# Moving the first hidden row's correction sum onto the TensorEngine, with `slot_a` as its home, and recounting the semaphores around it

A Trainium2 kernel in raw Bass, reviewed for correctness before it was run.

## The reference

~~~python
import numpy as np
import jax
import jax.numpy as jnp
def _softmax(x, axis=-1):
    return jax.nn.softmax(x, axis=axis)
def _gelu(x):
    return jax.nn.gelu(x, approximate=True)
def _silu(x):
    return jax.nn.silu(x)
def _sigmoid(x):
    return jax.nn.sigmoid(x)
def _layernorm(x, axis=-1, eps=1e-05):
    m = jnp.mean(x, axis=axis, keepdims=True)
    v = jnp.var(x, axis=axis, keepdims=True)
    return (x - m) / jnp.sqrt(v + eps)
def _scatter_add(tgt, idx, src, axis=0):
    return tgt.at[idx].add(src)
def _segment_sum(src, seg, n):
    return jax.ops.segment_sum(src, seg, n)
kernel_name = 'mk_flamingo_gated_d1_seqx_r4_a30753'
def setup_inputs(seed: int=0):
    np.random.seed(seed)
    _w = jnp.asarray
    def _rec_inputs():
        import jax
        import jax.numpy as jnp
        _rk = jax.random.key(seed)
        x = -0.0005207 + 1.001 * jax.random.normal(jax.random.fold_in(_rk, 1), (32, 256, 256), jnp.float32)
        _lenS = 256 - jax.random.randint(jax.random.fold_in(_rk, 7), (32,), 0, max(1, 256 // 4) + 1, jnp.int32)
        _lenS2 = 256 - jax.random.randint(jax.random.fold_in(_rk, 8), (32,), 0, max(1, 256 // 4) + 1, jnp.int32)
        _ctx_1024P = jax.random.normal(jax.random.fold_in(_rk, 11), (32, 16, 256), jnp.float32)
        _ctx_1024c = jax.random.dirichlet(jax.random.fold_in(_rk, 511), 0.3 * jnp.ones((16,), jnp.float32), (32, 256))
        _ctx_1024t = jnp.einsum('bsk,bkd->bsd', _ctx_1024c, _ctx_1024P)
        _ctx_1024t = _ctx_1024t * jax.lax.rsqrt(jnp.mean(jnp.square(_ctx_1024t)) + 1e-12) * 0.953939
        ctx_1024 = -5.72187e-05 + 0.999849 * (_ctx_1024t + 0.3 * jax.random.normal(jax.random.fold_in(_rk, 611), (32, 256, 256), jnp.float32))
        _g = jax.random.normal(jax.random.fold_in(_rk, 9001), (2, 1), jnp.float32)
        _g = jnp.sign(_g) * jnp.maximum(jnp.abs(_g), 1.0) + (_g == 0) * 1.0
        g_xattn = _g[0]
        g_ffn = _g[1]
        return (x, ctx_1024, g_xattn, g_ffn)
    x, ctx_1024, g_xattn, g_ffn = _rec_inputs()
    def _L0_xattn_setup():
        import jax, jax.numpy as jnp
        import numpy as np
        key = jax.random.key(seed)
        ks = jax.random.split(key, 5)
        b, n_q, n_kv = (16, 128, 1024)
        query_dim, context_dim, heads, dim_head = (256, 256, 16, 64)
        inner = heads * dim_head
        x = jax.random.normal(ks[0], (b, n_q, query_dim), dtype=jnp.float32)
        context = jax.random.normal(ks[1], (b, n_kv, context_dim), dtype=jnp.float32)
        Wq = jax.random.normal(ks[2], (query_dim, inner), dtype=jnp.float32) * query_dim ** (-0.5)
        Wkv = jax.random.normal(ks[3], (context_dim, 2 * inner), dtype=jnp.float32) * context_dim ** (-0.5)
        Wout = jax.random.normal(ks[4], (inner, query_dim), dtype=jnp.float32) * inner ** (-0.5)
        bout = jnp.zeros((query_dim,), dtype=jnp.float32)
        return {'x': x, 'context': context, 'Wq': Wq, 'Wkv': Wkv, 'Wout': Wout, 'bout': bout}
    _L0_xattn_all = _L0_xattn_setup()
    _L0_xattn_in = {k: v for k, v in _L0_xattn_all.items() if k in ('Wq', 'Wkv', 'Wout', 'bout')}
    del _L0_xattn_all
    def _L0_ffn_setup():
        import jax, jax.numpy as jnp
        import numpy as np
        LN_EPS = 1e-05
        def layernorm(x, g, b):
            mu = jnp.mean(x, axis=-1, keepdims=True)
            var = jnp.mean((x - mu) ** 2, axis=-1, keepdims=True)
            return (x - mu) * jax.lax.rsqrt(var + LN_EPS) * g + b
        def act_quant_fake(x):
            scale = 127.0 / jnp.clip(jnp.max(jnp.abs(x), axis=-1, keepdims=True), 1e-05)
            return jnp.clip(jnp.round(x * scale), -128.0, 127.0) / scale
        def weight_quant_fake(w):
            scale = 1.0 / jnp.clip(jnp.mean(jnp.abs(w)), 1e-05)
            return jnp.clip(jnp.round(w * scale), -1.0, 1.0) / scale
        def bitlinear(x, w, b):
            dqx = act_quant_fake(x)
            dqw = weight_quant_fake(w)
            return jnp.einsum('btd,hd->bth', dqx, dqw) + b
        key = jax.random.key(seed)
        ks = jax.random.split(key, 5)
        B, T, D, H = (8, 1024, 256, 1024)
        return {'x': jax.random.normal(ks[0], (B, T, D), dtype=jnp.float32), 'ln1_g': jnp.ones((D,), jnp.float32), 'ln1_b': jnp.zeros((D,), jnp.float32), 'w1': jax.random.normal(ks[1], (H, D), dtype=jnp.float32) * (1.0 / np.sqrt(D)), 'b1': jax.random.normal(ks[2], (H,), dtype=jnp.float32) * 0.02, 'ln2_g': jnp.ones((H,), jnp.float32), 'ln2_b': jnp.zeros((H,), jnp.float32), 'w2': jax.random.normal(ks[3], (D, H), dtype=jnp.float32) * (1.0 / np.sqrt(H)), 'b2': jax.random.normal(ks[4], (D,), jnp.float32) * 0.02}
    _L0_ffn_all = _L0_ffn_setup()
    _L0_ffn_in = {k: v for k, v in _L0_ffn_all.items() if k in ('ln1_g', 'ln1_b', 'w1', 'b1', 'ln2_g', 'ln2_b', 'w2', 'b2')}
    del _L0_ffn_all
    return {'x': x, 'ctx_1024': ctx_1024, 'g_xattn': g_xattn, 'g_ffn': g_ffn, 'L0_xattn_Wq': _L0_xattn_in['Wq'], 'L0_xattn_Wkv': _L0_xattn_in['Wkv'], 'L0_xattn_Wout': _L0_xattn_in['Wout'], 'L0_xattn_bout': _L0_xattn_in['bout'], 'L0_ffn_ln1_g': _L0_ffn_in['ln1_g'], 'L0_ffn_ln1_b': _L0_ffn_in['ln1_b'], 'L0_ffn_w1': _L0_ffn_in['w1'], 'L0_ffn_b1': _L0_ffn_in['b1'], 'L0_ffn_ln2_g': _L0_ffn_in['ln2_g'], 'L0_ffn_ln2_b': _L0_ffn_in['ln2_b'], 'L0_ffn_w2': _L0_ffn_in['w2'], 'L0_ffn_b2': _L0_ffn_in['b2']}
def reference(x, ctx_1024, g_xattn, g_ffn, L0_xattn_Wq, L0_xattn_Wkv, L0_xattn_Wout, L0_xattn_bout, L0_ffn_ln1_g, L0_ffn_ln1_b, L0_ffn_w1, L0_ffn_b1, L0_ffn_ln2_g, L0_ffn_ln2_b, L0_ffn_w2, L0_ffn_b2):
    import jax
    import jax.numpy as jnp
    def _L0_xattn_ref(x, context, Wq, Wkv, Wout, bout):
        import jax, jax.numpy as jnp
        import numpy as np
        heads, dim_head = (16, 64)
        b, n_q, _ = x.shape
        n_kv = context.shape[1]
        scale = dim_head ** (-0.5)
        q = x @ Wq
        kv = context @ Wkv
        k, v = jnp.split(kv, 2, axis=-1)
        def split_heads(t):
            bb, n, _ = t.shape
            return t.reshape(bb, n, heads, dim_head).transpose(0, 2, 1, 3)
        q, k, v = map(split_heads, (q, k, v))
        i_idx = jnp.arange(n_q)[:, None]
        j_idx = jnp.arange(n_kv)[None, :]
        mask = j_idx % n_q == i_idx
        sim = jnp.einsum('bhid,bhjd->bhij', q, k) * scale
        max_neg = -jnp.finfo(sim.dtype).max
        sim = jnp.where(mask[None, None, :, :], sim, max_neg)
        attn = jax.nn.softmax(sim, axis=-1)
        out = jnp.einsum('bhij,bhjd->bhid', attn, v)
        out = out.transpose(0, 2, 1, 3).reshape(b, n_q, heads * dim_head)
        return out @ Wout + bout
    def _L0_ffn_ref(x, ln1_g, ln1_b, w1, b1, ln2_g, ln2_b, w2, b2):
        import jax, jax.numpy as jnp
        import numpy as np
        LN_EPS = 1e-05
        def layernorm(x, g, b):
            mu = jnp.mean(x, axis=-1, keepdims=True)
            var = jnp.mean((x - mu) ** 2, axis=-1, keepdims=True)
            return (x - mu) * jax.lax.rsqrt(var + LN_EPS) * g + b
        def act_quant_fake(x):
            scale = 127.0 / jnp.clip(jnp.max(jnp.abs(x), axis=-1, keepdims=True), 1e-05)
            return jnp.clip(jnp.round(x * scale), -128.0, 127.0) / scale
        def weight_quant_fake(w):
            scale = 1.0 / jnp.clip(jnp.mean(jnp.abs(w)), 1e-05)
            return jnp.clip(jnp.round(w * scale), -1.0, 1.0) / scale
        def bitlinear(x, w, b):
            dqx = act_quant_fake(x)
            dqw = weight_quant_fake(w)
            return jnp.einsum('btd,hd->bth', dqx, dqw) + b
        h = layernorm(x, ln1_g, ln1_b)
        h = bitlinear(h, w1, b1)
        h = jax.nn.gelu(h, approximate=False)
        h = layernorm(h, ln2_g, ln2_b)
        h = bitlinear(h, w2, b2)
        return h
    x = x + jnp.tanh(g_xattn[0]) * _L0_xattn_ref(_layernorm(x, axis=-1), ctx_1024, L0_xattn_Wq, L0_xattn_Wkv, L0_xattn_Wout, L0_xattn_bout)
    x = x + jnp.tanh(g_ffn[0]) * _L0_ffn_ref(_layernorm(x, axis=-1), L0_ffn_ln1_g, L0_ffn_ln1_b, L0_ffn_w1, L0_ffn_b1, L0_ffn_ln2_g, L0_ffn_ln2_b, L0_ffn_w2, L0_ffn_b2)
    return x
_drawn_inputs = setup_inputs
def setup_inputs(seed=0):
    import zlib
    import numpy as np
    out = dict(_drawn_inputs(seed))
    spreads = {'L0_xattn_bout': (0.0, 0.1),
     'L0_ffn_ln1_g': (1.0, 0.2),
     'L0_ffn_ln1_b': (0.0, 0.1),
     'L0_ffn_ln2_g': (1.0, 0.2),
     'L0_ffn_ln2_b': (0.0, 0.1)}
    factors = {'L0_ffn_b1': 3.462, 'L0_ffn_b2': 4.375}
    for name, (base, spread) in spreads.items():
        noise = np.random.default_rng([zlib.crc32(name.encode()), seed]).standard_normal(out[name].shape)
        drawn = base * np.exp(spread * noise) if base else spread * noise
        out[name] = jnp.asarray(drawn.astype(out[name].dtype))
    for name, factor in factors.items():
        out[name] = (out[name] * factor).astype(out[name].dtype)
    return out
~~~

## The kernel before

This version passed the check below.

Parts that the change does not touch are left out, as marked.

~~~python
from contextlib import ExitStack
import concourse.bass as bass
from concourse import mybir
F32 = mybir.dt.float32
BF16 = mybir.dt.bfloat16
F16 = mybir.dt.float16
ALU = mybir.AluOpType
ACT = mybir.ActivationFunctionType
AX = mybir.AxisListType
P = 128
D = 256
H = 1024
KD = D // P
KH = H // P
T = 4
TOKENS = 32 * 256
S = TOKENS // (P * T)
LN_EPS = 1e-5
QEPS = 1e-5
QMAX = 127.0
ROUND = 1.5 * 2.0 ** 23
TINY = 2.0 ** -24
NPART = 3
NPROD = NPART * NPART
VEC = 4 * H // P
KINDS = 6
ROWS = 64
SETS = 6
# ... lines 29 to 33 left out
def block_kernel(nc, x, ctx_in, g_x, g_f, Wkv, Wout, bout, ln1_g, ln1_b, w1, b1, ln2_g, ln2_b, w2, b2,
# ... lines 35 to 38 left out
    parts_dram = nc.dram_tensor("split_vectors", (NPROD, 4 * H), BF16, kind="Internal").ap()
    stack = ExitStack()
    with stack:
        def sb(name, shape, dt=F32):
            return stack.enter_context(nc.sbuf_tensor(name, shape, dt))
        def sem(name):
            return stack.enter_context(nc.semaphore(name))
        ident_f = sb("ident_f", [P, P])
        ident_b = sb("ident_b", [P, P], BF16)
        ones_f = sb("ones_f", [P, P])
# ... lines 49 to 68 left out
        b1_rows = sb("b1_rows", [P, 2, H], BF16)
        ln2_rows = sb("ln2_rows", [P, 2, H], BF16)
        x_in = sb("x_in", [P, 2, T * D])
        c_in = sb("c_in", [P, 2, T * D])
# ... lines 73 to 80 left out
        y = sb("y", [P, 2, T, H])
        q2 = sb("q2", [P, T, H], F16)
        q2T = sb("q2T", [P, T, KH, P], F16)
        bn = sb("bn", [P, T, 6])
# ... lines 85 to 94 left out
        d1 = sb("d1", [P, 2, T])
        amax2 = sb("amax2", [P, T])
        amax2_g = sb("amax2_g", [P, T])
        amax2_inv = sb("amax2_inv", [P, T])
        s2 = sb("s2", [P, T])
        d2 = sb("d2", [P, 2, T])
        stat = sb("stat", [P, KINDS, T])
        rest = sb("rest", [P, T, KINDS])
        parts = sb("parts", [P, T, ROWS], BF16)
        rows = sb("rows", [P, 2, P], BF16)
        def lend(buffer, half, blocks):
            return buffer[:, 2 * half:2 * half + 2, :].rearrange("p t n -> p (t n)") \
                .rearrange("p (k n) -> p k n", k=blocks)
        wv_raw, wout_raw = lend(u, 0, KD), lend(u, 1, KH)
        w1_raw, w2_raw = lend(y[:, 1, :, :], 0, KH), lend(y[:, 1, :, :], 1, KD)
        wvT = lend(y[:, 0, :, :], 0, KH)
        slot_a, slot_b, slot_c = [stack.enter_context(nc.psum_tensor(n, [P, 1024], F32))
                                  for n in ("slot_a", "slot_b", "slot_c")]
        bank_q = stack.enter_context(nc.psum_tensor("bank_q", [P, 512], F32))
        bank_f = stack.enter_context(nc.psum_tensor("bank_f", [P, 512], F32))
# ... lines 115 to 126 left out
        wabs_done, wsum_done = sem("wabs_done"), sem("wsum_done")
        wscaled = sem("wscaled")
        wround_steps, wround_done = sem("wround_steps"), sem("wround_done")
        wT_done, wT_copied = sem("wT_done"), sem("wT_copied")
        x_loaded = [sem("x_loaded0"), sem("x_loaded1")]
        c_loaded = [sem("c_loaded0"), sem("c_loaded1")]
        stored = [sem("stored0"), sem("stored1")]
        q1T_in = sem("q1T_in")
        q2T_in = [sem(f"q2T_in{t}") for t in range(T)]
        ctxT_done, ctxT_copied = sem("ctxT_done"), sem("ctxT_copied")
        attn_done, x1_done = sem("attn_done"), sem("x1_done")
        bn_done, join_steps, var1_done = sem("bn_done"), sem("join_steps"), sem("var1_done")
        var2_done, rstd_done, std_done = sem("var2_done"), sem("rstd_done"), sem("std_done")
        split_steps = sem("split_steps")
        rows_done, rows_copied = sem("rows_done"), sem("rows_copied")
        gain1_done, shift1_done, h1_done = sem("gain1_done"), sem("shift1_done"), sem("h1_done")
        first_steps, first_ready = sem("first_steps"), sem("first_ready")
        q1_done = sem("q1_done")
        hid_done, gelu_done, square_done = sem("hid_done"), sem("gelu_done"), sem("square_done")
        gain2_done, corr_done, y_done = sem("gain2_done"), sem("corr_done"), sem("y_done")
        amax2_done = sem("amax2_done")
        second_steps, second_ready = sem("second_steps"), sem("second_ready")
        q2_done = sem("q2_done")
        ffn_done, final_done = sem("ffn_done"), sem("final_done")
        def second_count(k, pair):
            return k + 1 if k < S - 1 else k + 1 + pair
        bodies = range(-3, S + 2)
        def split_count(i):
            return 5 * (i + 2)
        block = stack.enter_context(nc.Block())
        @block.sync
        def _(sp):
            def load_context(k):
                wait(sp, ctxT_done, 2 * (k - 1))
                sp.dma_start(c_in[:, k % 2, :], c_v[k]).then_inc(c_loaded[k % 2], 16)
            def load_x(k):
                wait(sp, x1_done, 2 * (k - 1))
                sp.dma_start(x_in[:, k % 2, :], x_v[k]).then_inc(x_loaded[k % 2], 16)
            def turn_first(k):
                wait(sp, q1_done, k + 1)
                wait(sp, hid_done, T * k)
                sp.dma_start_transpose(q1T[:, :, :], q1[:, :, :].rearrange("p t d -> p (t d)")) \
                    .then_inc(q1T_in, 16)
            def turn_second(k, t):
                wait(sp, q2_done, T * k + t + 1)
                wait(sp, ffn_done, T * (k - 1) + t + 1)
                sp.dma_start_transpose(q2T[:, t, :, :], q2[:, t, :]).then_inc(q2T_in[t], 16)
            def store(k, h):
                cols = slice(h * T * D // 2, (h + 1) * T * D // 2)
                wait(sp, final_done, T * k + 2 * h + 2)
                sp.dma_start(o_v[k][:, cols],
# ... lines 178 to 193 left out
            for i in bodies:
# ... lines 195 to 199 left out
                if live(i - 3):
                    store(i - 3, 0)
                    store(i - 3, 1)
                if live(i + 4) and i + 4 > 1:
                    load_x(i + 4)
                if live(i + 5) and i + 5 > 1:
                    load_context(i + 5)
            store(S - 1, 0)
# ... lines 208 to 211 left out
        def _(pool):
            nc.gpsimd.memset(vec[:, :], 0.0).then_inc(vec_zero, 1)
            nc.gpsimd.memset(ident_f[:, :], 0.0).then_inc(consts, 1)
            nc.gpsimd.memset(ones_f[:, :], 1.0).then_inc(consts, 1)
            pool.wait_ge(consts, 2)
            nc.gpsimd.affine_select(out=ident_f[:, :], in_=ident_f[:, :], compare_op=ALU.not_equal,
                                    fill=1.0, base=0, pattern=[[-1, P]], channel_multiplier=1) \
                .then_inc(consts, 1)
            pool.wait_ge(consts, 3)
            nc.gpsimd.tensor_copy(ident_b[:, :], ident_f[:, :]).then_inc(consts, 1)
            nc.gpsimd.memset(ones_b[:, :], 1.0).then_inc(consts, 1)
            nc.gpsimd.memset(bout_rows[:, :], 0.0).then_inc(rows_zero, 1)
# ... lines 224 to 229 left out
            nc.gpsimd.memset(b1_rows[:, :, :].bitcast(F32), 0.0).then_inc(rows_zero, 1)
            nc.gpsimd.memset(ln2_rows[:, :, :].bitcast(F32), 0.0).then_inc(rows_zero, 1)
            pool.wait_ge(consts, 9)
            def body(i):
                def root(j):
                    wait(pool, var1_done, min(j + 2, S))
                    wait(pool, var2_done, j)
                    wait(pool, first_ready, min(j, S))
                    wait(pool, second_ready, j - 2)
                    nc.gpsimd.tensor_tensor(rstd[:, j % 2, :, :], var[:, :, :], half_neg[:, :, :],
                                            ALU.pow) \
                        .then_inc(rstd_done, 1)
                def gain_first(k):
                    wait(pool, x1_done, 2 * k + 2)
                    wait(pool, q1_done, k)
                    nc.gpsimd.tensor_tensor(
                        h1[:, :, :], x1[:, k % SETS, :, :],
                        g1_bc[:, :].unsqueeze(1).to_broadcast([P, T, D]), ALU.mult) \
                        .then_inc(gain1_done, 1)
                def gain(k, t):
                    wait(pool, q2_done, T * (k - 2) + t + 1)
                    wait(pool, gelu_done, T * k + t + 1)
                    nc.gpsimd.tensor_tensor(y[:, k % 2, t, :], u[:, t, :], g2_bc[:, :],
                                            ALU.mult).then_inc(gain2_done, 1)
                if -1 <= i <= S:
                    wait(pool, split_steps, split_count(i))
                if i == -1:
                    pool.wait_ge(g1_in, 16)
                if i == 0:
                    pool.wait_ge(g2_in, 16)
                if live(i - 1):
                    gain(i - 1, 2)
                    gain(i - 1, 3)
                if live(i + 1):
                    gain_first(i + 1)
                if live(i):
                    gain(i, 0)
                    gain(i, 1)
                if -1 <= i + 1 <= S:
                    root(i + 1)
            for i in bodies:
                body(i)
        @block.scalar
        def _(act):
# ... lines 274 to 287 left out
            act.dma_start(tg[:, 1:2], g_f.rearrange("(a n) -> a n", a=1).to_broadcast([P, 1])) \
                .then_inc(gates_in, 16)
            for n, slot in enumerate((slot_a, slot_b)):
                act.wait_ge(wv_turned, n + 1)
                nc.scalar.copy(wvT[:, 4 * n:4 * n + 4, :].rearrange("p k d -> p (k d)"), slot[:, :]) \
# ... lines 293 to 301 left out
            def take_context(k, h):
                half = slice(512 * h, 512 * (h + 1))
                wait(act, ctxT_done, 2 * k + h + 1)
                wait(act, attn_done, 2 * (k - 1) + h + 1)
                nc.scalar.copy(ctxT[:, half], bank_q[:, :]).then_inc(ctxT_copied, 1)
            take_context(0, 0)
            act.wait_ge(parts_out, 16 * NPART)
# ... lines 309 to 314 left out
            load_rows(b1_rows[:, :, :].rearrange("p a n -> p (a n)"), 0, 4, H)
            load_rows(ln2_rows[:, :, :].rearrange("p a n -> p (a n)"), H, 2, H)
            load_rows(ln2_rows[:, :, :].rearrange("p a n -> p (a n)"), 2 * H, 3, H)
            load_rows(b2_rows[:, :], 3 * H + 3 * D, 5, D)
            act.wait_ge(wvo_done, 1)
            nc.scalar.copy(wvo[:, :, :].rearrange("p k d -> p (k d)"), slot_c[:, 0:KD * D]) \
                .then_inc(wvo_copied, 1)
            def weight_copies(w, dst):
                for n, slot in enumerate((slot_a, slot_b)):
                    act.wait_ge(wT_done, 2 * w + n + 1)
                    nc.scalar.activation(dst[n], slot[:, :], ACT.Copy, bias=-ROUND) \
                        .then_inc(wT_copied, 1)
            def body(i):
                def quantise_first(k, t):
                    if t == 0:
                        wait(act, first_ready, k + 1)
                        wait(act, q1T_in, 16 * k)
                    op = nc.scalar.activation(q1[:, t, :], h1[:, t, :], ACT.Copy,
                                              scale=s1[:, t:t + 1])
                    if t == T - 1:
                        op.then_inc(q1_done, 1)
                def quantise(k, t):
                    wait(act, second_ready, second_count(k, t // 2))
                    wait(act, q2T_in[t], 16 * k)
                    nc.scalar.activation(q2[:, t, :], y[:, k % 2, t, :], ACT.Copy,
                                         scale=s2[:, t:t + 1]).then_inc(q2_done, 1)
                def take_rows():
                    wait(act, rows_done, i + 2)
                    wait(act, shift1_done, min(i + 1, S))
                    wait(act, corr_done, T * (i - 1))
                    wait(act, hid_done, T * min(i, S))
                    wait(act, ffn_done, T * (i - 2))
                    nc.scalar.copy(rows[:, :, :].rearrange("p a n -> p (a n)"),
                                   slot_c[:, 0:P].bitcast(BF16)).then_inc(rows_copied, 1)
                def gelu(t):
                    wait(act, hid_done, T * i + t + 1)
                    wait(act, gain2_done, T * (i - 1) + t + 1)
                    if t == 0:
                        wait(act, var2_done, i)
                    nc.scalar.activation(u[:, t, :], (slot_a, slot_b)[t % 2][:, :], ACT.Gelu,
                                         scale=d1[:, i % 2, t:t + 1], accum_out=usum[:, t:t + 1]) \
                        .then_inc(gelu_done, 1)
                def square(t):
                    wait(act, gelu_done, T * i + t + 1)
                    wait(act, square_done, T * i + t - 1)
                    nc.scalar.activation(junk[:, t % 2, :], u[:, t, :], ACT.Square, scale=-float(H),
                                         bias=usum[:, t:t + 1], accum_out=usq[:, t:t + 1]) \
                        .then_inc(square_done, 1)
                if i == -2:
                    weight_copies(0, [w1T[:, k, :] for k in range(KD)])
# ... lines 365 to 379 left out
                if live(i):
                    gelu(0)
                    square(0)
                if live(i + 3) and i > -3:
                    take_context(i + 3, 0)
                if live(i):
# ... lines 386 to 390 left out
                    square(3)
                if live(i + 3) and i > -3:
                    take_context(i + 3, 1)
            for i in bodies:
                body(i)
        @block.vector
        def _(dve):
# ... lines 398 to 411 left out
            def sum_weights(w):
                dve.wait_ge((w1_in, w2_in)[w], 16)
                nc.vector.tensor_reduce(wsum[:, w:w + 1], raw(w), AX.X, ALU.add,
                                        apply_absolute_value=True).then_inc(wabs_done, 1)
            def scale_weights(w):
                one = slice(w, w + 1)
                base = 4 + 2 * w
                dve.wait_ge(wsum_done, w + 1)
                nc.vector.tensor_scalar(wmean[:, one], bank_f[:, one], 1.0 / (D * H), QEPS, ALU.mult,
                                        ALU.max).then_inc(prep, 1)
                dve.wait_ge(prep, base + 1)
                nc.vector.reciprocal(wscale[:, one], wmean[:, one]).then_inc(prep, 1)
                dve.wait_ge(prep, base + 2)
                if w == 0:
                    nc.vector.tensor_scalar(deq[:, one], wmean[:, one], 1.0 / (QMAX * TINY), None,
                                            ALU.mult)
                else:
                    nc.vector.tensor_scalar(deq[:, one], wmean[:, one], tg[:, 1:2],
                                            1.0 / (QMAX * TINY), ALU.mult, ALU.mult)
                nc.vector.tensor_scalar(deq_inv[:, one], wscale[:, one], QMAX * TINY, None, ALU.mult) \
                    .then_inc(wscaled, 1)
            def round_weights(w, n):
                if n == 0:
                    dve.wait_ge(prep, 6 + 2 * w)
                    nc.vector.tensor_scalar(raw(w), raw(w), wscale[:, w:w + 1], ROUND, ALU.mult,
                                            ALU.add).then_inc(wround_steps, 1)
                else:
                    dve.wait_ge(wround_steps, w + 1)
                    nc.vector.tensor_scalar(raw(w), raw(w), ROUND + 1.0, ROUND - 1.0, ALU.min,
                                            ALU.max).then_inc(wround_done, 1)
            def body(i):
                def deviations():
# ... lines 444 to 448 left out
                def split(n):
                    shape = [P, T, KINDS, NPART]
                    if n == 0:
                        wait(dve, std_done, min(i + 2, S + 2))
                        wait(dve, join_steps, 3 * min(i + 2, S))
                        wait(dve, first_ready, min(i + 1, S))
                        wait(dve, second_ready, second_count(i - 2, 1))
                        wait(dve, var2_done, min(i, S))
                        wait(dve, rows_done, i + 1)
                    else:
                        wait(dve, split_steps, split_count(i - 1) + n)
                    if n % 2 == 0:
                        value = (stat_t, rest[:, :, :], rest[:, :, :])[n // 2]
                        op = nc.vector.tensor_copy(
                            parts_q[:, :, :, 3 * (n // 2):3 * (n // 2) + 3],
                            value.unsqueeze(3).to_broadcast(shape))
                    else:
                        value = (stat_t, rest[:, :, :])[n // 2]
                        op = nc.vector.tensor_tensor(rest[:, :, :], value,
# ... lines 468 to 485 left out
                def join(k, n):
# ... lines 487 to 499 left out
                    elif n == 2:
                        wait(dve, join_steps, 3 * k + 2)
                        nc.vector.scalar_tensor_tensor(
                            out=var[:, 0, :], in0=gap1[:, :], scalar=D / 4.0, in1=var[:, 0, :],
                            op0=ALU.mult, op1=ALU.add).then_inc(join_steps, 1)
                    else:
                        wait(dve, join_steps, 3 * k + 3)
                        nc.vector.tensor_scalar(var[:, 0, :], var[:, 0, :], (1.0 + LN_EPS) / D,
# ... lines 508 to 515 left out
                def first(k, n):
                    if n == 0:
                        wait(dve, h1_done, k + 1)
                        nc.vector.tensor_reduce(amax1[:, :], h1[:, :, :], AX.X, ALU.max,
                                                apply_absolute_value=True).then_inc(first_steps, 1)
                    elif n == 1:
                        wait(dve, first_steps, 4 * k + 1)
                        nc.vector.tensor_tensor(amax1_g[:, :], amax1[:, :], rstd[:, i % 2, 0, :],
                                                ALU.mult).then_inc(first_steps, 1)
                    elif n == 2:
                        wait(dve, first_steps, 4 * k + 2)
                        nc.vector.tensor_scalar(amax1_g[:, :], amax1_g[:, :], QEPS, None, ALU.max) \
                            .then_inc(first_steps, 1)
                    elif n == 3:
                        wait(dve, first_steps, 4 * k + 3)
                        nc.vector.reciprocal(amax1_inv[:, :], amax1_g[:, :]).then_inc(first_steps, 1)
                    else:
                        wait(dve, first_steps, 4 * k + 4)
                        wait(dve, gelu_done, T * (k - 1))
                        wait(dve, q1_done, k)
                        if k == 0:
                            dve.wait_ge(wscaled, 1)
                        nc.vector.tensor_scalar(stat[:, 4, :], amax1_inv[:, :], deq_inv[:, 0:1], None,
                                                ALU.mult)
                        nc.vector.tensor_scalar(d1[:, k % 2, :], amax1_g[:, :], deq[:, 0:1], None,
                                                ALU.mult)
                        nc.vector.scalar_tensor_tensor(
                            out=s1[:, :], in0=amax1_inv[:, :], scalar=QMAX * TINY,
                            in1=rstd[:, i % 2, 0, :], op0=ALU.mult, op1=ALU.mult).then_inc(first_ready, 1)
                def row(k, t):
                    line = y[:, k % 2, t, :]
                    wait(dve, corr_done, T * k + t + 1)
                    wait(dve, gain2_done, T * k + t + 1)
                    nc.vector.tensor_tensor(line, line, slot_c[:, :], ALU.add).then_inc(y_done, 1)
                def row_max(k, t):
                    wait(dve, y_done, T * k + t + 1)
                    nc.vector.tensor_reduce(amax2[:, t:t + 1], y[:, k % 2, t, :], AX.X, ALU.max,
                                            apply_absolute_value=True).then_inc(amax2_done, 1)
                def second(k, n, those=slice(0, T)):
                    base = 4 * (k + those.start // 2)
                    if n == 0:
                        wait(dve, amax2_done, T * k + those.stop)
                        nc.vector.tensor_tensor(amax2_g[:, those], amax2[:, those],
                                                rstd[:, i % 2, 1, those], ALU.mult).then_inc(second_steps, 1)
                    elif n == 1:
                        wait(dve, second_steps, base + 1)
                        nc.vector.tensor_scalar(amax2_g[:, those], amax2_g[:, those], QEPS, None,
                                                ALU.max).then_inc(second_steps, 1)
                    elif n == 2:
                        wait(dve, second_steps, base + 2)
                        if k == 0:
                            dve.wait_ge(wscaled, 2)
                        nc.vector.reciprocal(amax2_inv[:, those], amax2_g[:, those]) \
                            .then_inc(second_steps, 1)
                        nc.vector.tensor_scalar(d2[:, k % 2, those], amax2_g[:, those], deq[:, 1:2],
                                                None, ALU.mult).then_inc(second_steps, 1)
                    else:
                        wait(dve, second_steps, base + 4)
                        wait(dve, q2_done, T * (k - 1) + those.stop)
                        nc.vector.tensor_scalar(stat[:, 5, those], amax2_inv[:, those],
                                                deq_inv[:, 1:2], None, ALU.mult)
                        nc.vector.scalar_tensor_tensor(
                            out=s2[:, those], in0=amax2_inv[:, those], scalar=QMAX * TINY,
                            in1=rstd[:, i % 2, 1, those], op0=ALU.mult, op1=ALU.mult) \
                            .then_inc(second_ready, 1)
# ... lines 581 to 614 left out
                if i == -2:
                    scale_weights(1)
                    round_weights(1, 0)
                if splitting:
                    split(2)
                if live(i + 2):
                    statistics(i + 2, 1)
                if splitting:
                    split(3)
                if live(i - 3):
                    final(i - 3, 2)
                if splitting:
                    split(4)
                if live(i - 3):
                    final(i - 3, 3)
                if live(i + 2):
                    residual(i + 2, 1)
                    statistics(i + 2, 2)
                    statistics(i + 2, 3)
                if live(i - 1):
                    row(i - 1, 0)
                    row_max(i - 1, 0)
                    row(i - 1, 1)
                    row_max(i - 1, 1)
                    if i == S:
                        for n in range(4):
                            second(i - 1, n, slice(0, 2))
                    row(i - 1, 2)
                    row_max(i - 1, 2)
                if live(i - 1):
                    row(i - 1, 3)
                    row_max(i - 1, 3)
                if live(i - 2):
                    final(i - 2, 0)
                    final(i - 2, 1)
                if live(i + 1):
                    shift_first(i + 1)
                for n in range(4):
                    if live(i + 2):
                        join(i + 2, n)
                if live(i):
                    variance(i)
                if live(i + 1):
                    first(i + 1, 0)
                for n in range(4):
                    if i == S:
                        second(i - 1, n, slice(2, 4))
                    elif live(i - 1):
                        second(i - 1, n)
                    if live(i + 1):
                        first(i + 1, n + 1)
                if i == -2:
                    round_weights(1, 1)
            for i in bodies:
                body(i)
            body(S + 2)
        @block.tensor
        def _(pe):
            pe.wait_ge(consts, 9)
            pe.wait_ge(wv_in, 16)
            for n, slot in enumerate((slot_a, slot_b)):
                for m in range(4):
                    for k in range(KD):
                        turned = nc.tensor.transpose(
                            slot[:, m * D + k * P:m * D + (k + 1) * P],
                            wv_raw[:, k, (4 * n + m) * P:(4 * n + m + 1) * P], ident_f[:, :])
                turned.then_inc(wv_turned, 1)
            def turn_context(k, h):
                if h == 0:
                    wait(pe, c_loaded[k % 2], 16 * (k // 2 + 1))
                    wait(pe, x1_done, 2 * k)
                else:
                    wait(pe, ctxT_copied, 2 * k + 1)
                for b in range(T * KD // 2):
                    c = h * T * KD // 2 + b
                    turned = nc.tensor.transpose(bank_q[:, b * P:(b + 1) * P],
                                                 c_in[:, k % 2, c * P:(c + 1) * P],
                                                 ident_f[:, :])
                turned.then_inc(ctxT_done, 1)
            turn_context(0, 0)
            pe.wait_ge(wout_in, 16)
            pe.wait_ge(wv_copied, 2)
            def combine(k):
                for m in range(KH):
                    product = nc.tensor.matmul(slot_c[:, k * D:(k + 1) * D],
                                               wvT[:, m, k * P:(k + 1) * P], wout_raw[:, m, :],
                                               start=(m == 0), stop=(m == KH - 1))
                return product
            def sum_weights(w):
                pe.wait_ge(wabs_done, w + 1)
                nc.tensor.matmul(bank_f[:, w:w + 1], ones_f[:, :], wsum[:, w:w + 1],
                                 start=True, stop=True).then_inc(wsum_done, 1)
            def turn_weights(w, blocks):
                pe.wait_ge(wround_done, w + 1)
                for n, slot in enumerate((slot_a, slot_b)):
                    wait(pe, wT_copied, (2 * w + n - 1) if w else 0)
                    for j in range(8):
                        turned = nc.tensor.transpose(slot[:, j * P:(j + 1) * P], blocks(n, j),
                                                     ident_f[:, :])
                    turned.then_inc(wT_done, 1)
            combine(0)
            turn_context(0, 1)
            sum_weights(0)
            combine(1).then_inc(wvo_done, 1)
            def body(i):
                def attention(k, h):
                    if h == 0:
                        wait(pe, ctxT_copied, 2 * k + 2)
                    else:
                        wait(pe, x1_done, 2 * k + 1)
                    for t in (2 * h, 2 * h + 1):
                        acc = bank_q[:, (t % 2) * D:(t % 2 + 1) * D]
                        nc.tensor.matmul(acc, ones_b[:, :], bout_rows[:, :], start=True, stop=False)
                        for j in range(KD):
                            b = t * KD + j
                            product = nc.tensor.matmul(acc, ctxT[:, b * P:(b + 1) * P], wvo[:, j, :],
                                                       start=False, stop=(j == KD - 1))
                    product.then_inc(attn_done, 1)
                def turn_rows():
                    wait(pe, split_steps, split_count(i))
                    wait(pe, h1_done, min(i + 1, S))
                    wait(pe, y_done, T * (i - 1))
                    for a in range(2):
                        turned = nc.tensor.transpose(
                            slot_c[:, a * P // 2:(a + 1) * P // 2].bitcast(BF16),
                            parts[:, 2 * a:2 * a + 2, :].rearrange("p t r -> p (t r)"),
                            ident_b[:, :])
                    turned.then_inc(rows_done, 1)
                def correction(k, t):
                    wait(pe, rows_copied, k + 3)
                    wait(pe, y_done, T * k + t)
                    for n in range(2):
                        terms = nc.tensor.matmul(slot_c[:, 512 * n:512 * (n + 1)], rows[:, t // 2, :],
                                                 ln2_rows[:, t % 2, 512 * n:512 * (n + 1)],
                                                 start=True, stop=True)
                    terms.then_inc(corr_done, 1)
                def shift_first(k):
                    wait(pe, rows_copied, k + 1)
                    wait(pe, y_done, T * (k - 1))
                    for a in range(2):
                        terms = nc.tensor.matmul(slot_c[:, 512 * a:512 * (a + 1)], rows[:, a, :],
                                                 ln1_rows[:, :], start=True, stop=True)
                    terms.then_inc(shift1_done, 1)
                def hidden(t):
                    slot = (slot_a, slot_b)[t % 2]
                    if t == 0:
                        wait(pe, q1T_in, 16 * (i + 1))
                        wait(pe, rows_copied, i + 2)
                    wait(pe, gelu_done, T * i + t - 1)
                    for n in range(2):
                        half = slice(512 * n, 512 * (n + 1))
                        nc.tensor.matmul(slot[:, half], rows[:, t // 2, :], b1_rows[:, t % 2, half],
                                         start=True, stop=False)
                        for k in range(KD):
                            product = nc.tensor.matmul(slot[:, half], q1T[:, t * KD + k, :],
                                                       w1T[:, k, half], start=False,
                                                       stop=(k == KD - 1))
                    product.then_inc(hid_done, 1)
                def second_product(k, pair):
                    wait(pe, rows_copied, k + 4)
                    wait(pe, final_done, T * k + 2 * pair)
                    nc.tensor.matmul(bank_f[:, :], rows[:, pair, :], b2_rows[:, :], start=True,
                                     stop=False)
                    for t in (2 * pair, 2 * pair + 1):
                        wait(pe, q2T_in[t], 16 * (k + 1))
                        for j in range(KH):
                            product = nc.tensor.matmul(bank_f[:, (t % 2) * D:(t % 2 + 1) * D],
                                                       q2T[:, t, j, :], w2T[:, j, :], start=False,
                                                       stop=(t % 2 == 1 and j == KH - 1))
                        product.then_inc(ffn_done, 1)
                if i == -3:
                    turn_weights(0, lambda n, j: w1_raw[:, j, n * P:(n + 1) * P])
                    sum_weights(1)
                    pe.wait_ge(wvo_copied, 1)
                    pe.wait_ge(bout_in, 16)
                if live(i + 2):
                    attention(i + 2, 1)
                if i == -1:
                    pe.wait_ge(rows_in, 16 * 12)
                if i == 0:
                    pe.wait_ge(wT_copied, 4)
                if -1 <= i <= S + 1:
                    turn_rows()
                if live(i - 1):
                    correction(i - 1, 0)
                if live(i + 3) and i > -3:
                    turn_context(i + 3, 0)
                if live(i):
                    hidden(0)
                if live(i - 1):
                    correction(i - 1, 1)
                if live(i):
                    hidden(1)
                if live(i - 1):
                    correction(i - 1, 2)
                if live(i):
                    hidden(2)
                if live(i - 1):
                    correction(i - 1, 3)
                if live(i - 2):
                    second_product(i - 2, 0)
                if live(i):
                    hidden(3)
                if live(i + 1):
                    shift_first(i + 1)
                if live(i + 3) and i > -3:
                    turn_context(i + 3, 1)
                if live(i - 2):
                    second_product(i - 2, 1)
                if live(i + 3):
                    attention(i + 3, 0)
                if i == -2:
                    turn_weights(1, lambda n, j: w2_raw[:, j % KD, (4 * n + j // KD) * P:
                                                        (4 * n + j // KD + 1) * P])
            for i in bodies:
                body(i)
_INS = ['x', 'ctx_1024', 'g_xattn', 'g_ffn', 'L0_xattn_Wkv', 'L0_xattn_Wout', 'L0_xattn_bout',
        'L0_ffn_ln1_g', 'L0_ffn_ln1_b', 'L0_ffn_w1', 'L0_ffn_b1', 'L0_ffn_ln2_g', 'L0_ffn_ln2_b',
        'L0_ffn_w2', 'L0_ffn_b2']
def kernel(**inputs):
    import numpy as _np
    import concourse.bacc as _bacc
    from concourse import mybir as _mybir
    from concourse.bass_utils import run_bass_kernel_spmd as _run
    nc = _bacc.Bacc("TRN2", target_bir_lowering=False, num_devices=1)
    arrays, args = {}, []
    for name in _INS:
        a = _np.ascontiguousarray(inputs[name])
        arrays[f"in_{name}"] = a
        args.append(nc.dram_tensor(f"in_{name}", a.shape, _mybir.dt.from_np(a.dtype),
                                   kind="ExternalInput").ap())
    shape = inputs['x'].shape
    args.append(nc.dram_tensor("out_0", shape, _mybir.dt.float32, kind="ExternalOutput").ap())
# ... lines 848 to 851 left out
~~~

## The change

For row `t == 0` of every block, the second layer norm's correction and the gained activation are now summed in PSUM. `head` runs the `rows` by `ln2_rows` matmul into `slot_a`, then adds `y` through an fp32 identity matmul. `row_max` and `quantise` read that sum straight from `slot_a`, which spares the VectorEngine one add of 1024 columns per block and shortens the `slot_c` ping-pong from four rounds to three. A new semaphore `head_done` orders the new step, and the waits on `corr_done` and `y_done` are recounted from four to three per block.

~~~diff
--- before.py
+++ after.py
@@ -143,8 +143,9 @@
         first_steps, first_ready = sem("first_steps"), sem("first_ready")
         q1_done = sem("q1_done")
         hid_done, gelu_done, square_done = sem("hid_done"), sem("gelu_done"), sem("square_done")
         gain2_done, corr_done, y_done = sem("gain2_done"), sem("corr_done"), sem("y_done")
+        head_done = sem("head_done")
         amax2_done = sem("amax2_done")
         second_steps, second_ready = sem("second_steps"), sem("second_ready")
         q2_done = sem("q2_done")
         ffn_done, final_done = sem("ffn_done"), sem("final_done")
@@ -246,9 +247,12 @@
                         h1[:, :, :], x1[:, k % SETS, :, :],
                         g1_bc[:, :].unsqueeze(1).to_broadcast([P, T, D]), ALU.mult) \
                         .then_inc(gain1_done, 1)
                 def gain(k, t):
-                    wait(pool, q2_done, T * (k - 2) + t + 1)
+                    if t == 0:
+                        wait(pool, head_done, k - 1)
+                    else:
+                        wait(pool, q2_done, T * (k - 2) + t + 1)
                     wait(pool, gelu_done, T * k + t + 1)
                     nc.gpsimd.tensor_tensor(y[:, k % 2, t, :], u[:, t, :], g2_bc[:, :],
                                             ALU.mult).then_inc(gain2_done, 1)
                 if -1 <= i <= S:
@@ -335,14 +339,15 @@
                         op.then_inc(q1_done, 1)
                 def quantise(k, t):
                     wait(act, second_ready, second_count(k, t // 2))
                     wait(act, q2T_in[t], 16 * k)
-                    nc.scalar.activation(q2[:, t, :], y[:, k % 2, t, :], ACT.Copy,
-                                         scale=s2[:, t:t + 1]).then_inc(q2_done, 1)
+                    nc.scalar.activation(q2[:, t, :], y[:, k % 2, t, :] if t else slot_a[:, :],
+                                         ACT.Copy, scale=s2[:, t:t + 1]).then_inc(q2_done, 1)
                 def take_rows():
                     wait(act, rows_done, i + 2)
                     wait(act, shift1_done, min(i + 1, S))
-                    wait(act, corr_done, T * (i - 1))
+                    wait(act, corr_done, 3 * (i - 1))
+                    wait(act, head_done, i - 1)
                     wait(act, hid_done, T * min(i, S))
                     wait(act, ffn_done, T * (i - 2))
                     nc.scalar.copy(rows[:, :, :].rearrange("p a n -> p (a n)"),
                                    slot_c[:, 0:P].bitcast(BF16)).then_inc(rows_copied, 1)
@@ -543,14 +548,18 @@
                             out=s1[:, :], in0=amax1_inv[:, :], scalar=QMAX * TINY,
                             in1=rstd[:, i % 2, 0, :], op0=ALU.mult, op1=ALU.mult).then_inc(first_ready, 1)
                 def row(k, t):
                     line = y[:, k % 2, t, :]
-                    wait(dve, corr_done, T * k + t + 1)
+                    wait(dve, corr_done, 3 * k + t)
                     wait(dve, gain2_done, T * k + t + 1)
                     nc.vector.tensor_tensor(line, line, slot_c[:, :], ALU.add).then_inc(y_done, 1)
                 def row_max(k, t):
-                    wait(dve, y_done, T * k + t + 1)
-                    nc.vector.tensor_reduce(amax2[:, t:t + 1], y[:, k % 2, t, :], AX.X, ALU.max,
+                    if t == 0:
+                        wait(dve, head_done, k + 1)
+                    else:
+                        wait(dve, y_done, 3 * k + t)
+                    nc.vector.tensor_reduce(amax2[:, t:t + 1],
+                                            y[:, k % 2, t, :] if t else slot_a[:, :], AX.X, ALU.max,
                                             apply_absolute_value=True).then_inc(amax2_done, 1)
                 def second(k, n, those=slice(0, T)):
                     base = 4 * (k + those.start // 2)
                     if n == 0:
@@ -631,25 +640,25 @@
                     residual(i + 2, 1)
                     statistics(i + 2, 2)
                     statistics(i + 2, 3)
                 if live(i - 1):
-                    row(i - 1, 0)
-                    row_max(i - 1, 0)
                     row(i - 1, 1)
                     row_max(i - 1, 1)
                     if i == S:
+                        row_max(i - 1, 0)
                         for n in range(4):
                             second(i - 1, n, slice(0, 2))
                     row(i - 1, 2)
                     row_max(i - 1, 2)
-                if live(i - 1):
                     row(i - 1, 3)
                     row_max(i - 1, 3)
                 if live(i - 2):
                     final(i - 2, 0)
                     final(i - 2, 1)
                 if live(i + 1):
                     shift_first(i + 1)
+                if live(i - 1) and i < S:
+                    row_max(i - 1, 0)
                 for n in range(4):
                     if live(i + 2):
                         join(i + 2, n)
                 if live(i):
@@ -732,34 +741,46 @@
                     product.then_inc(attn_done, 1)
                 def turn_rows():
                     wait(pe, split_steps, split_count(i))
                     wait(pe, h1_done, min(i + 1, S))
-                    wait(pe, y_done, T * (i - 1))
+                    wait(pe, y_done, 3 * (i - 1))
                     for a in range(2):
                         turned = nc.tensor.transpose(
                             slot_c[:, a * P // 2:(a + 1) * P // 2].bitcast(BF16),
                             parts[:, 2 * a:2 * a + 2, :].rearrange("p t r -> p (t r)"),
                             ident_b[:, :])
                     turned.then_inc(rows_done, 1)
                 def correction(k, t):
                     wait(pe, rows_copied, k + 3)
-                    wait(pe, y_done, T * k + t)
+                    wait(pe, y_done, 3 * k + t - 1)
                     for n in range(2):
                         terms = nc.tensor.matmul(slot_c[:, 512 * n:512 * (n + 1)], rows[:, t // 2, :],
                                                  ln2_rows[:, t % 2, 512 * n:512 * (n + 1)],
                                                  start=True, stop=True)
                     terms.then_inc(corr_done, 1)
+                def head(k):
+                    wait(pe, rows_copied, k + 3)
+                    wait(pe, gelu_done, min(T * (k + 1) + 3, T * S))
+                    wait(pe, gain2_done, T * k + 1)
+                    for n in range(2):
+                        half = slice(512 * n, 512 * (n + 1))
+                        nc.tensor.matmul(slot_a[:, half], rows[:, 0, :], ln2_rows[:, 0, half],
+                                         start=True, stop=False)
+                        total = nc.tensor.matmul(slot_a[:, half], ident_f[:, :], y[:, k % 2, 0, half],
+                                                 start=False, stop=True)
+                    total.then_inc(head_done, 1)
                 def shift_first(k):
                     wait(pe, rows_copied, k + 1)
-                    wait(pe, y_done, T * (k - 1))
+                    wait(pe, y_done, 3 * (k - 1))
                     for a in range(2):
                         terms = nc.tensor.matmul(slot_c[:, 512 * a:512 * (a + 1)], rows[:, a, :],
                                                  ln1_rows[:, :], start=True, stop=True)
                     terms.then_inc(shift1_done, 1)
                 def hidden(t):
                     slot = (slot_a, slot_b)[t % 2]
                     if t == 0:
                         wait(pe, q1T_in, 16 * (i + 1))
+                        wait(pe, q2_done, T * (i - 2) + 1)
                         wait(pe, rows_copied, i + 2)
                     wait(pe, gelu_done, T * i + t - 1)
                     for n in range(2):
                         half = slice(512 * n, 512 * (n + 1))
@@ -795,29 +816,29 @@
                     pe.wait_ge(wT_copied, 4)
                 if -1 <= i <= S + 1:
                     turn_rows()
                 if live(i - 1):
-                    correction(i - 1, 0)
+                    correction(i - 1, 1)
                 if live(i + 3) and i > -3:
                     turn_context(i + 3, 0)
                 if live(i):
                     hidden(0)
                 if live(i - 1):
-                    correction(i - 1, 1)
+                    correction(i - 1, 2)
                 if live(i):
                     hidden(1)
                 if live(i - 1):
-                    correction(i - 1, 2)
+                    correction(i - 1, 3)
                 if live(i):
                     hidden(2)
-                if live(i - 1):
-                    correction(i - 1, 3)
                 if live(i - 2):
                     second_product(i - 2, 0)
                 if live(i):
                     hidden(3)
                 if live(i + 1):
                     shift_first(i + 1)
+                if live(i - 1):
+                    head(i - 1)
                 if live(i + 3) and i > -3:
                     turn_context(i + 3, 1)
                 if live(i - 2):
                     second_product(i - 2, 1)
~~~

## The check

The check is the build for the chip, then a run in the instruction-level simulator with its race detector on. The run must end, and the outputs must be finite and agree with the reference within bounds. The ways it can end:

A. it passes
B. a data race: two accesses to the same memory (SBUF, PSUM or DRAM) that nothing orders, a PSUM bank conflict among them
C. a semaphore race: a wait that different increments can meet, or an increment or clear that is not ordered with a wait and can change what the wait sees
D. deadlock or hang: instructions wait on each other for ever, whether the build finds the cycle, the simulator stops, or the run times out
E. NaN or inf turns up in an output or on the way
F. wrong values: finite, but they differ from the reference by more than the check allows
G. a read of memory that was never written or still holds another tile's data, or an access out of bounds
H. the build refuses the kernel: no space, an operand or instruction that the hardware rules do not allow, or a check of the builder such as low-precision accumulation
I. the chip stops the program with an error

## The review, before the run

`S` is 8192 / 512 = 16 and bodies run from -3 to 17. Engines execute in program order, so each moved call must be checked against the other engines' orders.

**Counts.**
- `y_done` and `corr_done` now rise by 3 per block. `row(k, t)` waits `corr_done` 3k+t, `correction(k, t)` waits `y_done` 3k+t-1, and `row_max` waits 3k+t. For t = 1, 2, 3 these match.
- `turn_rows` waits 3(i-1), and `shift_first(k)` waits 3(k-1). Both cover every earlier row.
- `take_rows` at i = 17 asks for `corr_done` 48 and `head_done` 16, which are the final totals.
- `amax2_done` still rises by 4 per block. Before the last block, `second` waits for all four. In the last block, rows 1 and 0 come first and give the 4k+2 that the first pair needs.

**`slot_a`.**
- `head(k)` waits `gelu_done` min(4(k+1)+3, 64), so `gelu(2)` of the same body has read the slot.
- `row_max(k, 0)` waits `head_done` k+1. `quantise(k, 0)` follows through `second_ready`.
- `hidden(0)` of body k+2 waits `q2_done` 4k+1, so both readers are finished before the overwrite.
- The visible ACT code leaves room for `quantise` only before `gelu(0)`, so that wait makes no cycle.

**`y` and `rows`.**
- `gain(k, 0)` waits `head_done` k-1, which is `head(k-2)`, the only reader left of that row.
- `head` waits `gain2_done` 4k+1 before it reads `y`.
- `take_rows` waits `head_done` i-1 before it overwrites `rows`.

**Operands and numerics.** Each `head` matmul writes 512 fp32 columns, which is one bank. Each half opens with `start=True` and closes with `stop=True`, with no other group open in that bank. fp32 matmuls are already used in `sum_weights`. The identity product keeps the value of the old add apart from rounding.

**Steady trips, i < 16.** DVE runs rows 1, 2, 3, then `shift_first(i + 1)`, then `row_max(i - 1, 0)`. PE runs corrections 1, 2, 3, then `shift_first`, then `head`. The two orders agree.

**Last block, i = S = 16, k = 15.** This is the place that deserves the least trust. The DVE order is:
1. `row(15, 1)`, which brings `y_done` to 46.
2. `row_max(15, 1)`.
3. `row_max(15, 0)`, under `if i == S:`, which waits `head_done` 16.
4. `second` on the first pair.
5. `row(15, 2)`, which would bring `y_done` to 47.

The PE order has no special case for i = S:
1. `correction(15, 1)`, which waits `y_done` 45.
2. `correction(15, 2)`, which waits `y_done` 46.
3. `correction(15, 3)`, which waits 3·15+3-1 = 47.
4. `second_product(14, 0)`.
5. `head(15)`, which brings `head_done` to 16.

PE stops at `correction(15, 3)` until `row(15, 2)` has run. DVE cannot reach `row(15, 2)` because it stands at `row_max(15, 0)` waiting for `head(15)`. `head(15)` is behind `correction(15, 3)` in the PE stream. No other instruction increments `y_done` or `head_done`, so the cycle is closed.

Before the change this early pair was sound: rows 0 and 1 needed only corrections 0 and 1, both issued before correction 3. Now row 0's value comes last on PE while DVE still demands it second. A repair is to issue `head(S - 1)` before `correction(S - 1, 3)` on PE when i = S, where `slot_a` is free once `gelu_done` reaches 64. Another is to move `row_max(i - 1, 0)` and the first `second` pair after row 3, with that pair's wait on `amax2_done` recounted so that it covers `row_max(i - 1, 0)`.

No earlier race, refused operand or unwritten read turned up in the changed code, so trips up to i = 15 should run cleanly.

A 1%, B 1%, C 1%, D 95%, E 0.3%, F 0.7%, G 0.3%, H 0.5%, I 0.2%.

Forecast: D

## The result

The version deadlocked.

~~~text
DeadlockException: Deadlock detected!
simulate(): machine quiescent with 14 timeline(s) still parked — deadlock:
  core 0 I-1695: parked on SemWait { wait: SyncWait { sync_type: semaphore, id: 167, ant_name: Some("second_ready"), wait_mode: sem_ge_imm, wait_value: Some(16), wait_reg: None }, receive_overhead_ns: 4 }
  core 0 I-3352: parked on SemWait { wait: SyncWait { sync_type: semaphore, id: 164, ant_name: Some("head_done"), wait_mode: sem_ge_imm, wait_value: Some(16), wait_reg: None }, receive_overhead_ns: 7 }
  core 0 I-3354: parked on DeviceAcquire { device: Engine { engine: DVE, component: WAIT_STAGE }, role: OTHER, parts: DeviceParts { mask: 65535, mode: 0 } }
  core 0 I-3356: parked on DeviceAcquire { device: Engine { engine: DVE, component: WAIT_STAGE }, role: OTHER, parts: DeviceParts { mask: 65535, mode: 0 } }
  core 0 I-3358: parked on DeviceAcquire { device: Engine { engine: DVE, component: WAIT_STAGE }, role: OTHER, parts: DeviceParts { mask: 65535, mode: 0 } }
  core 0 I-3359: parked on DeviceAcquire { device: Engine { engine: DVE, component: WAIT_STAGE }, role: OTHER, parts: DeviceParts { mask: 65535, mode: 0 } }
  core 0 I-3361: parked on DeviceAcquire { device: Engine { engine: DVE, component: WAIT_STAGE }, role: OTHER, parts: DeviceParts { mask: 65535, mode: 0 } }
  core 0 I-398: parked on SemWait { wait: SyncWait { sync_type: semaphore, id: 168, ant_name: Some("q2_done"), wait_mode: sem_ge_imm, wait_value: Some(61), wait_reg: None }, receive_overhead_ns: 0 }
  core 0 I-5416: parked on DeviceAcquire { device: Engine { engine: PE, component: WAIT_STAGE }, role: OTHER, parts: DeviceParts { mask: 65535, mode: 0 } }
  core 0 I-5416: parked on SemWait { wait: SyncWait { sync_type: semaphore, id: 163, ant_name: Some("y_done"), wait_mode: sem_ge_imm, wait_value: Some(47), wait_reg: None }, receive_overhead_ns: 29 }
  core 0 I-5417: parked on DeviceAcquire { device: Engine { engine: PE, component: WAIT_STAGE }, role: OTHER, parts: DeviceParts { mask: 65535, mode: 0 } }
  core 0 I-5419: parked on DeviceAcquire { device: Engine { engine: PE, component: WAIT_STAGE }, role: OTHER, parts: DeviceParts { mask: 65535, mode: 0 } }
  core 0 I-5528: parked on SemWait { wait: SyncWait { sync_type: semaphore, id: 96, ant_name: Some("barrier_Pool_Activation_PE_DVE_SP_gather"), wait_mode: sem_ge_imm, wait_value: Some(4), wait_reg: None }, receive_overhead_ns: 8 }
  Core 0: DVE waits for PE, PE waits for DVE.
[cut]
~~~

## The repair

A later version passed the same check. Against the failing version:

~~~diff
--- before.py
+++ after.py
@@ -812,37 +812,39 @@
                     attention(i + 2, 1)
                 if i == -1:
                     pe.wait_ge(rows_in, 16 * 12)
                 if i == 0:
                     pe.wait_ge(wT_copied, 4)
                 if -1 <= i <= S + 1:
                     turn_rows()
                 if live(i - 1):
                     correction(i - 1, 1)
+                if i == S:
+                    head(i - 1)
                 if live(i + 3) and i > -3:
                     turn_context(i + 3, 0)
                 if live(i):
                     hidden(0)
                 if live(i - 1):
                     correction(i - 1, 2)
                 if live(i):
                     hidden(1)
                 if live(i - 1):
                     correction(i - 1, 3)
                 if live(i):
                     hidden(2)
                 if live(i - 2):
                     second_product(i - 2, 0)
                 if live(i):
                     hidden(3)
                 if live(i + 1):
                     shift_first(i + 1)
-                if live(i - 1):
+                if live(i - 1) and i < S:
                     head(i - 1)
                 if live(i + 3) and i > -3:
                     turn_context(i + 3, 1)
                 if live(i - 2):
                     second_product(i - 2, 1)
                 if live(i + 3):
                     attention(i + 3, 0)
                 if i == -2:
                     turn_weights(1, lambda n, j: w2_raw[:, j % KD, (4 * n + j // KD) * P:
~~~

## Which parts matter

Each of these was run through the same check:

- only the part of the repair at lines 821 to 821 (from `if live(i + 3) and i > -3:`) of the failing version: failed with a data race ("PsumBankConflict: PSUM bank conflict (core 0): PE WRITE(slot_a) and the earlier Activation READ(slot_a) both use PSUM bank 0, partitions 0-31, and nothing orders them: the earlier instruction is Activation instruction #337 and engine PE is only synchronized with Activation instructions through #334. Two engines may not access one 2048-byte PSUM bank within the same 32-partition quadrant at the same time, reads included and whether or not their bytes overlap (here partitions 0-127 on Activation and 0-127 on PE): the bank is one single-ported RAM per parti")
- only the part of the repair at lines 839 to 839 (from `if live(i - 1):`) of the failing version: deadlocked, as before

## Why

The fault is a different order of row 0's work on two engines in the last block, where `i` is `S` = 16 and `k` is 15.

**VectorEngine, code order at i = 16.** Of block 15's steps `row(15, 1)` comes first, and it brings `y_done` to 3·15 + 1 = 46. `row_max(15, 1)` follows. Then the branch `if i == S:` issues `row_max(i - 1, 0)`, whose new wait is `wait(dve, head_done, k + 1)`, that is 16. Only after that come the first pair of `second` and `row(15, 2)`, which would bring `y_done` to 47.

**TensorEngine, code order at i = 16.** `correction(15, 1)` waits for `y_done` 45 and `correction(15, 2)` for 46, and both are met. `correction(15, 3)` waits for 3·15 + 3 - 1 = 47. Behind it stand `second_product(14, 0)` and then `head(15)`, the only source of the sixteenth `head_done`.

So the VectorEngine waits at `row_max(15, 0)` for `head(15)`. The TensorEngine has not reached `head(15)`, because it waits at `correction(15, 3)` for `row(15, 2)`. That instruction is behind `row_max(15, 0)`.

The tool shows both values: I-3352 parked on `head_done` with 16, and I-5416 on `y_done` with 47. It also prints "DVE waits for PE, PE waits for DVE."

Two other entries are consequences. `second_ready` 16 is `second_count(15, 0)`, the wait of `quantise(15, 0)`. `q2_done` 61 is `T * 15 + 0 + 1`, the wait of `turn_second(15, 0)`.

Earlier trips escape because there `row_max(i - 1, 0)` was moved behind rows 1 to 3 and `shift_first`. That matches `head` standing behind the corrections and `shift_first` on the TensorEngine. Only the special case for the last block kept row 0 early.

**The repair.** The inserted `if i == S:` with `head(i - 1)` right after `correction(15, 1)` breaks the cycle. `head(15)` needs three things:
- `rows_copied` 18, which `correction(15, 1)` already needed;
- `gelu_done` 64;
- `gain2_done` 61.

None of these depends on `row(15, 2)`. `row_max(15, 0)` then finds `head_done` at 16, and `row(15, 2)` and `correction(15, 3)` follow in turn. This is a cure, since the missing producer now comes before the wait that held it back.

The second part, `and i < S`, stops `head(15)` from being issued again at its old place. Both parts are needed.

With only the inserted call, the run failed with a PSUM bank conflict: a TensorEngine write of `slot_a` against an earlier ScalarEngine read that nothing orders. The second `head(15)` has the same waits, all met already, and none of them covers `quantise(15, 0)`, which reads `slot_a`. That read fits the message. The other candidate, `quantise(14, 0)`, would also have met the first `head(15)`, which passes in the full repair. The message's instruction #337 is not counted out here.

With only `and i < S`, `head(15)` is never issued, and the run deadlocked.

The recounts from four to three per block, and the changes to `gain`, `take_rows`, `quantise` and `hidden`, stay untouched in the passing version.

**Not settled.** `head(15)` placed between corrections 2 and 3, and the VectorEngine-side reorder, were not run. The printed lines do not show what orders `quantise(14, 0)` before `head(15)`. The message does not name the engine parked at the end barrier.

## On a chip

It would hang on a chip as well: VectorEngine instructions and TensorEngine matmuls each start in program order, and both waits are plain semaphore waits that only instructions stuck behind the other wait would satisfy. The Trainium skill's page "Debugging Trainium Hangs" names unsatisfiable semaphore waits as a cause of kernel hangs that end in the execution timeout. No chip run is shown.

## The review in hindsight

The review was right, in both the letter and the place. What decided it was writing the two engines' orders for `i = S` separately from the steady trips and putting numbers on the waits: `head_done` 16 on one side, `y_done` 47 on the other. The tool printed exactly these two values. Its first suggested repair, `head(S - 1)` before `correction(S - 1, 3)`, is the direction that passed, though the passing version puts it even before `correction(15, 2)`.

There is one real gap. The review wrote that "`slot_a` is free once `gelu_done` reaches 64" and, earlier, that `hidden(0)` of body k+2 protects the readers. At `i = S` there is no `hidden(0)`, since it stands under `if live(i):`. So for k = 14 the wait on `q2_done` that protects `quantise(14, 0)` in other trips is missing, and `head` itself waits for no `q2_done`. At the old place of `head`, `second_product(14, 0)` just ahead of it covers that read through `q2T_in[0]`; at the place the review suggested, that wait comes later. The passing run shows that the check found an order at the earlier place, but the review did not look for it.

It also did not say that the old call of `head` must be dropped at `i = S`. The run with only the inserted call failed with a bank conflict for that reason.

## What to carry to other kernels

When a producer moves to the end of one engine's stream, list every consumer on the other engines, special cases of the last trip included, and compare the two orders trip by trip. A steady-state reorder can be right while an `if i == S:` branch still demands the old order. When a call is issued earlier for one trip, remove it from its old place in that trip: here the duplicate wrote a PSUM tensor with nothing ordering it against another engine's read, and the run failed with a bank conflict.
